# A change to a kernel

A Trainium2 kernel in raw Bass. Each change is traced through the code before it is run; then its result is given, and at the end why.

## The inputs

The reference program's inputs, by name, type and shape:

~~~text
x: float32 [256, 512]
src: int32 [4096]
dst: int32 [4096]
edge_weight: float32 [4096]
L0_gnn_W: float32 [512, 512]
L0_gnn_b: float32 [512]
L0_gnn_diffusion_weights: float32 [4]
L0_ffn_gw1: float32 [512, 256]
L0_ffn_gb1: float32 [256]
L0_ffn_gw2: float32 [256, 8]
L0_ffn_gb2: float32 [8]
L0_ffn_we1: float32 [8, 512, 1024]
L0_ffn_be1: float32 [8, 1024]
L0_ffn_we2: float32 [8, 1024, 512]
L0_ffn_be2: float32 [8, 512]
L1_gnn_weight: float32 [512, 512]
L1_gnn_bias: float32 [512]
L1_ffn_Wr: float32 [8, 512]
L1_ffn_W1: float32 [8, 64, 512]
L1_ffn_W2: float32 [8, 512, 64]
L2_gnn_alpha: float32 [1]
L2_gnn_beta: float32 [1]
L2_gnn_sigma: float32 [1]
L2_ffn_Wg: float32 [512, 16]
L2_ffn_bg: float32 [16]
L2_ffn_We: float32 [16, 512, 512]
L2_ffn_be: float32 [16, 512]
L3_gnn_W: float32 [512, 1024]
L3_gnn_b: float32 [512]
L3_ffn_Wr: float32 [512, 8]
L3_ffn_br: float32 [8]
L3_ffn_W1: float32 [8, 512, 64]
L3_ffn_b1: float32 [8, 64]
L3_ffn_W2: float32 [8, 64, 512]
L3_ffn_b2: float32 [8, 512]
~~~

## The kernel

This version passes the check below. Parts that the changes do not touch are left out, as marked.

~~~python
from contextlib import ExitStack
import concourse.bass as bass
from concourse import mybir
ALU = mybir.AluOpType
ACT = mybir.ActivationFunctionType
F32 = mybir.dt.float32
F32R = mybir.dt.float32r
BF16 = mybir.dt.bfloat16
I32 = mybir.dt.int32
U32 = mybir.dt.uint32
AX_X = mybir.AxisListType.X
P = 128
N = 256
NT = N // P
D = 512
DC = D // P
EDGES = 4096
EC = EDGES // P
EU = 4
HU = 8
EXPERTS = 8
H0 = 1024
HC = H0 // P
LN_EPS = 1e-5
NORM_FLOOR = 1e-12
DIFFUSION_STEPS = 3
SMOOTH_STEPS = 10
GATES2 = 16
def build(nc, x, src, dst, edge_weight, L0_gnn_W, L0_gnn_b, L0_gnn_diffusion_weights, L0_ffn_gw1, L0_ffn_gb1,
# ... lines 30 to 33 left out
    with ExitStack() as ctx:
        def sb(name, shape, dt=F32):
            return ctx.enter_context(nc.sbuf_tensor(name, shape, dt))
        sems = {}
        def sig(name):
            if name not in sems:
                sems[name] = ctx.enter_context(nc.semaphore(name))
            return sems[name]
# ... lines 42 to 44 left out
        GIVEN = {
# ... lines 46 to 55 left out
        def at(stage, name, n):
            given = GIVEN[name]
            return sig(name), n + sum(k for s, k in given.items() if every.index(s) < every.index(stage))
        X = sb("X", [P, NT, D])
# ... lines 60 to 65 left out
        other = halves[:, 1]
        cur = sb("cur", [P, NT, D])
        acc = sb("acc", [P, NT, D])
# ... lines 69 to 89 left out
        spread = sb("spread", [EXPERTS, D])
        edge_i = sb("edge_i", [P, 2, EC], I32)
        edge_f = sb("edge_f", [P, 2, EC])
        ew = sb("ew", [P, EC])
        ew_hi = sb("ew_hi", [P, EC], F32R)
        ew_lo = sb("ew_lo", [P, EC])
        hot_sr = sb("hot_sr", [P, EU, N], F32R)
        hot_dw = sb("hot_dw", [P, EU, 2 * N], F32R)
        cnt = sb("cnt", [P, NT, N])
        adj = sb("adj", [P, NT, N])
        adj_sum = sb("adj_sum", [P, NT])
        adj_inv = sb("adj_inv", [P, NT])
        adj_last = sb("adj_last", [P, NT])
        wgt = sb("wgt", [P, NT, N])
        wgtT = sb("wgtT", [P, NT, N])
        mean_w = sb("mean_w", [P, NT, N])
        deg_inv = sb("deg_inv", [P, N])
        diff_w = sb("diff_w", [P, DIFFUSION_STEPS + 1])
        bias_rows = sb("bias_rows", [70, P])
        bias_cols = sb("bias_cols", [P, 70])
        gb2_b = sb("gb2_b", [P, EXPERTS])
        br_b = sb("br_b", [P, EXPERTS])
        bg_b = sb("bg_b", [P, GATES2])
        be2_sb = sb("be2_sb", [EXPERTS, D])
        b2_sb = sb("b2_sb", [EXPERTS, D])
        b0_b = sb("b0_b", [P, D])
# ... lines 116 to 138 left out
        cw = sb("cw", [P, NT, EXPERTS])
        cwT = sb("cwT", [EXPERTS, N])
        chosen = sb("chosen", [P, NT, EXPERTS], BF16)
        slot = sb("slot", [P, NT, EXPERTS])
        before = sb("before", [P, 4, 4 + EXPERTS])
        plan = sb("plan", [P, 2, EXPERTS], I32)
        off_diag = sb("off_diag", [P, NT, N])
        norm_diag = sb("norm_diag", [P, NT, P])
        cross = supT[:, 0:2, :]
        sim = supT[:, 2:4, :]
        sup = sb("sup", [P, NT, N])
        loopT = sb("loopT", [P, NT, N])
        loop = sb("loop", [P, NT, N])
        loopTs = sb("loopTs", [P, NT, N])
        twoT = sb("twoT", [P, NT, N])
        sc = sb("sc", [P, 16])
        norm = sb("norm", [P, NT])
        r2 = sb("r2", [P, NT])
        rb = sb("rb", [P, NT])
        meanT = sb("meanT", [P, DC])
        pick = sb("pick", [P, 8], U32)
        w0 = sb("w0", [P, DC, D])
# ... lines 161 to 170 left out
        hot_s, hot_d = hots[:, 0], hots[:, 1]
# ... lines 172 to 176 left out
        PS = ctx.enter_context(nc.psum_tensor("PS", [P, 8, 512], F32))
        TR, OUT, SMALL, HID0, HID = 0, 2, 4, 4, 6
        YB, GB = 6, 7
        block = ctx.enter_context(nc.Block())
        @block.sync
        def _(sp):
            def load(to, of, name):
                sp.dma_start(to, of).then_inc(sig(name), 16)
            def load_expert(e, u):
                load(we1_ring[u], L0_ffn_we1[bass.ds(e, 1)].rearrange("a (c p) n -> p (a c) n", p=P), f"ld_we1_slot{u}")
                load(we2_ring[u], L0_ffn_we2[bass.ds(e, 1)].rearrange("a (k p) n -> p (a k) n", p=P), f"ld_we2_slot{u}")
            load(X[:], x.rearrange("(t p) d -> p t d", p=P), "ld_x")
            load(edge_i[:, 0, :], src.rearrange("(p j) -> p j", p=P), "ld_edges")
            load(edge_i[:, 1, :], dst.rearrange("(p j) -> p j", p=P), "ld_edges")
            load(w0[:], L0_gnn_W.rearrange("(c p) n -> p c n", p=P), "ld_w0")
            load(b0_b[:], L0_gnn_b.partition_broadcast(P), "ld_b0")
            load(diff_w[:], L0_gnn_diffusion_weights.partition_broadcast(P), "ld_b0")
            load(bias_rows[0:64, :], L0_ffn_be1.rearrange("e (k p) -> (e k) p", p=P), "ld_bias_rows")
            load(bias_rows[64:66, :], L0_ffn_gb1.rearrange("(k p) -> k p", p=P), "ld_bias_rows")
            load(bias_rows[66:70, :], L3_ffn_b1.rearrange("(a e) f -> a (e f)", a=4), "ld_bias_rows")
            load(gw1[:], L0_ffn_gw1.rearrange("(c p) n -> p c n", p=P), "ld_gate0")
            load(gw2[:], L0_ffn_gw2.rearrange("(c p) n -> p c n", p=P), "ld_gate0")
            load(gb2_b[:], L0_ffn_gb2.partition_broadcast(P), "ld_gate0")
            load(be2_sb[:], L0_ffn_be2, "ld_be2")
            load(ew[:], edge_weight.rearrange("(p j) -> p j", p=P), "ld_ew")
            load_expert(0, 0)
# ... lines 203 to 216 left out
            for c in range(DC):
                load(w2_raw[:, c, :].rearrange("p (e f) -> p e f", e=EXPERTS),
                     L1_ffn_W2[:, c * P:(c + 1) * P, :].rearrange("e p f -> p e f"), "ld_w2_raw")
            sp.wait_ge(sig("counted"), 1)
            load_expert(1, 1)
            with sp.Fori(1, EXPERTS // 2) as g:
# ... lines 223 to 246 left out
        def _(pool):
            g = nc.gpsimd
            g.iota(iota[:], [[1, N]], base=0, channel_multiplier=0,
                   allow_small_or_imprecise_dtypes=True).then_inc(sig("const_iota"), 1)
            g.memset(ident[:], 0.0).then_inc(sig("pool_fill"), 1)
            g.memset(ones[:], 1.0).then_inc(sig("pool_fill"), 1)
# ... lines 253 to 256 left out
            def inverse_std(s):
                for t in range(NT):
                    pool.wait_ge(*at(s, "var", t + 1))
                    g.tensor_scalar(rstd[:, t:t + 1], mv[:, t, 1:2], LN_EPS, None, ALU.add).then_inc(sig("var_eps"), 1)
                    pool.wait_ge(sig("var_eps"), NT * every.index(s) + t + 1)
                    g.tensor_tensor(rstd[:, t:t + 1], rstd[:, t:t + 1], neg_half[:, t:t + 1],
                                    ALU.pow).then_inc(sig("rstd"), 1)
            inverse_std("G0")
            g.iota(iota8[:], [[1, EXPERTS]], base=0, channel_multiplier=0,
                   allow_small_or_imprecise_dtypes=True).then_inc(sig("const_iota"), 1)
            g.memset(ones_b[:], 1.0).then_inc(sig("const_upto"), 1)
            g.memset(before[:], 0.0).then_inc(sig("const_upto"), 1)
            pool.wait_ge(sig("const_upto"), 1)
            g.affine_select(out=upto[:], in_=ones_b[:], compare_op=ALU.is_ge, fill=0.0, base=0,
# ... lines 271 to 280 left out
            for t in range(NT):
                g.affine_select(out=off_diag[:, t, :], in_=off_diag[:, t, :], compare_op=ALU.not_equal, fill=0.0,
                                base=t * P, pattern=[[-1, N]], channel_multiplier=1).then_inc(sig("const_mask"), 1)
            for s in ("F0", "G1", "F1", "G2"):
                inverse_std(s)
            pool.wait_ge(sig("G2_sumsq"), NT)
# ... lines 287 to 292 left out
        def _(dve):
            v = nc.vector
            own = [0]
            def done(ins):
                own[0] += 1
                ins.then_inc(sig("dve_own"), 1)
                dve.wait_ge(sig("dve_own"), own[0])
            def norm_tile(s, t):
                done(v.bn_stats(bn[:, t, :], X[:, t, :]))
                v.bn_aggr(mv[:, t, :], bn[:, t, :]).then_inc(sig("var"), 1)
                dve.wait_ge(*at(s, "rstd", t + 1))
                v.tensor_scalar(xn[:, t, :], X[:, t, :], mv[:, t, 0:1], rstd[:, t:t + 1],
                                ALU.subtract, ALU.mult).then_inc(sig("xn"), 1)
            def top2(s, t, bias, softmax_of_two):
                dve.wait_ge(*at(s, "logits", t + 1))
                of = PS[:, SMALL + t, 0:EXPERTS]
                if bias is None:
                    done(v.tensor_copy(lg[:, t, 0:EXPERTS], of))
                else:
                    done(v.tensor_tensor(lg[:, t, 0:EXPERTS], of, bias[:], ALU.add))
                done(v.max(mx[:, t, :], lg[:, t, 0:EXPERTS]))
                v.tensor_scalar(neg_m[:, t:t + 1], mx[:, t, 0:1], -1.0, None, ALU.mult).then_inc(sig("neg_m"), 1)
                dve.wait_ge(*at(s, "exp", t + 1))
                done(v.reciprocal(rs[:, t:t + 1], sm[:, t:t + 1]))
                done(v.tensor_scalar(sw[:, t, :], ex[:, t, 0:EXPERTS], rs[:, t:t + 1], None, ALU.mult))
                done(v.max(m2[:, t, :], sw[:, t, :]))
                if softmax_of_two:
                    v.tensor_tensor(gap[:, t:t + 1], m2[:, t, 1:2], m2[:, t, 0:1],
                                    ALU.subtract).then_inc(sig("F0_gap"), 1)
                done(v.max_index(ix[:, t, :], m2[:, t, :], sw[:, t, :]))
                done(v.tensor_copy(ixf[:, t, :], ix[:, t, 0:2]))
                if softmax_of_two:
                    done(v.tensor_scalar(chosen[:, t, :], iota8[:], ixf[:, t, 0:1], None, ALU.is_equal))
                    v.scalar_tensor_tensor(chosen[:, t, :], in0=iota8[:], scalar=ixf[:, t, 1:2], in1=chosen[:, t, :],
                                           op0=ALU.is_equal, op1=ALU.add).then_inc(sig("F0_chosen"), 1)
                    dve.wait_ge(sig("F0_gap_exp"), t + 1)
                    done(v.tensor_scalar(pw[:, t, 0:1], gap[:, t:t + 1], 1.0, None, ALU.add))
                    done(v.reciprocal(pw[:, t, 0:1], pw[:, t, 0:1]))
                    done(v.tensor_tensor(pw[:, t, 1:2], pw[:, t, 0:1], gap[:, t:t + 1], ALU.mult))
                    weight = pw
                else:
                    weight = m2
                v.tensor_scalar(cwa[:, t, :], iota8[:], ixf[:, t, 0:1], weight[:, t, 0:1], ALU.is_equal, ALU.mult)
                done(v.tensor_scalar(cwb[:, t, :], iota8[:], ixf[:, t, 1:2], weight[:, t, 1:2],
                                     ALU.is_equal, ALU.mult))
                v.tensor_tensor(cw[:, t, :], cwa[:, t, :], cwb[:, t, :], ALU.add).then_inc(sig("cw"), 1)
            def take_cwT(s, t):
                dve.wait_ge(*at(s, "cwT_ps", t + 1))
                v.tensor_copy(cwT[:, t * P:(t + 1) * P], PS[0:EXPERTS, SMALL + t, 0:P]).then_inc(sig("cwT"), 1)
            def take_support(s):
                dve.wait_ge(*at(s, "supT_ps", 1))
                v.tensor_copy(supT[:, 0:2, :], PS[:, TR, :]).then_inc(sig("supT0"), 1)
            dve.wait_ge(sig("ld_x"), 16)
            for t in range(NT):
                norm_tile("G0", t)
            dve.wait_ge(sig("ld_edges"), 32)
            dve.wait_ge(sig("const_iota"), 1)
            done(v.tensor_copy(edge_f[:], edge_i[:]))
            ends8 = edge_f[:].rearrange("p s (g u) -> p s g u", u=HU)
            hot_s8 = hot_s.rearrange("p (g u) n -> p g u n", u=HU)
            hot_d8 = hot_d.rearrange("p (g u) n -> p g u n", u=HU)
            with dve.Fori(0, EC // HU) as i:
                for u in range(HU):
                    v.tensor_scalar(hot_s8[:, bass.ds(i, 1), u], iota[:], ends8[:, 0, bass.ds(i, 1), u], None,
                                    ALU.is_equal)
                    v.tensor_scalar(hot_d8[:, bass.ds(i, 1), u], iota[:], ends8[:, 1, bass.ds(i, 1), u], None,
                                    ALU.is_equal).then_inc(sig("hot"), 1)
            dve.wait_ge(sig("ld_b0"), 32)
            for t in range(NT):
                dve.wait_ge(sig("G0_h"), t + 1)
                v.tensor_tensor(cur[:, t, :], PS[:, OUT + t, :], b0_b[:], ALU.add).then_inc(sig("G0_cur"), 1)
            dve.wait_ge(sig("counted"), 1)
            for t in range(NT):
                v.tensor_copy(cnt[:, t, :], PS[:, 4 + t, 0:N]).then_inc(sig("cnt"), 1)
            dve.wait_ge(sig("cntT"), 1)
            for t in range(NT):
                ins = v.tensor_tensor(adj[:, t, :], cnt[:, t, :], PS[:, 6 + t, 0:N], ALU.add)
            done(ins)
            for t in range(NT):
                ins = v.tensor_scalar(adj[:, t, :], adj[:, t, :], 1.0, 0.0, ALU.min, ALU.add,
                                      accum_out=adj_sum[:, t:t + 1])
            done(ins)
            for t in range(NT):
                v.tensor_tensor(adj[:, t, t * P:(t + 1) * P], adj[:, t, t * P:(t + 1) * P], ident[:],
                                ALU.add).then_inc(sig("adj"), 1)
            done(v.tensor_scalar(adj_inv[:], adj_sum[:], 1.0, 1.0, ALU.add, ALU.max))
            done(v.reciprocal(adj_inv[:], adj_inv[:]))
            v.tensor_scalar(adj_last[:], adj_inv[:], diff_w[:, DIFFUSION_STEPS:DIFFUSION_STEPS + 1], None, ALU.mult)
            for t in range(NT):
                ins = v.tensor_scalar(acc[:, t, :], cur[:, t, :], diff_w[:, 0:1], None, ALU.mult)
            done(ins)
            for k in range(1, DIFFUSION_STEPS):
                z = (cur, other)[k % 2]
                for t in range(NT):
                    dve.wait_ge(sig("G0_step"), NT * (k - 1) + t + 1)
                    v.tensor_scalar(z[:, t, :], PS[:, (TR, OUT)[k % 2] + t, :], adj_inv[:, t:t + 1], None,
                                    ALU.mult).then_inc(sig("G0_cur"), 1)
                dve.wait_ge(sig("G0_cur"), NT * (k + 1))
                for t in range(NT):
                    ins = v.scalar_tensor_tensor(acc[:, t, :], in0=z[:, t, :], scalar=diff_w[:, k:k + 1],
                                                 in1=acc[:, t, :], op0=ALU.mult, op1=ALU.add)
                done(ins)
            for t in range(NT):
                dve.wait_ge(sig("G0_step"), NT * (DIFFUSION_STEPS - 1) + t + 1)
                done(v.scalar_tensor_tensor(acc[:, t, :], in0=PS[:, (TR, OUT)[DIFFUSION_STEPS % 2] + t, :],
                                            scalar=adj_last[:, t:t + 1], in1=acc[:, t, :], op0=ALU.mult, op1=ALU.add))
                done(v.scalar_tensor_tensor(X[:, t, :], in0=acc[:, t, :], scalar=0.0, in1=X[:, t, :],
                                            op0=ALU.max, op1=ALU.add))
                norm_tile("F0", t)
            dve.wait_ge(sig("bias_ps"), 1)
            v.tensor_copy(bias_cols[:], PS[:, 7, 256:326]).then_inc(sig("bias_cols"), 1)
            dve.wait_ge(sig("ld_gate0"), 48)
            dve.wait_ge(sig("const_iota"), 2)
            for t in range(NT):
                top2("F0", t, gb2_b, True)
            dve.wait_ge(sig("F0_place"), 1)
            place = PS[:, GB, 0:NT * EXPERTS].rearrange("p (t e) -> p t e", t=NT)
            done(v.tensor_tensor(slot[:], place, chosen[:], ALU.mult))
            done(v.tensor_scalar(slot[:], slot[:], -1.0, None, ALU.add))
            def pick_tokens(e):
                for t in range(NT):
                    ins = v.tensor_scalar(pickT[:, t, :], iota[:, 0:P], slot[:, t, bass.ds(e, 1)], None, ALU.is_equal)
                ins.then_inc(sig("F0_pickT"), 1)
            pick_tokens(0)
            done(v.tensor_scalar(before[:, 0, 4:4 + EXPERTS], PS[:, GB, 2 * EXPERTS:3 * EXPERTS], float(P), None,
                                 ALU.is_gt))
            v.tensor_copy(plan[:, 0, :], before[:, 0, 4:4 + EXPERTS])
            done(v.tensor_tensor(before[:, 1, 4:4 + EXPERTS], before[:, 0, 3:3 + EXPERTS],
                                 before[:, 0, 2:2 + EXPERTS], ALU.add))
            for k in range(1, 3):
                done(v.tensor_tensor(before[:, k + 1, 4:4 + EXPERTS], before[:, k, 4:4 + EXPERTS],
                                     before[:, k, 4 - 2 ** k:4 - 2 ** k + EXPERTS], ALU.add))
            v.tensor_copy(plan[:, 1, :], before[:, 3, 4:4 + EXPERTS]).then_inc(sig("F0_plan"), 1)
            dve.wait_ge(sig("ld_ew"), 16)
            done(v.tensor_copy(ew_hi[:], ew[:]))
# ... lines 428 to 431 left out
            def weighted(g):
                for u in range(EU):
                    v.tensor_scalar(hot_sr[:, u, :], iota[:], ends[:, 0, bass.ds(g, 1), u], None, ALU.is_equal)
                    v.tensor_scalar(hot_dw[:, u, 0:N], iota[:], ends[:, 1, bass.ds(g, 1), u],
                                    hi[:, bass.ds(g, 1), u], ALU.is_equal, ALU.mult)
                    v.tensor_scalar(hot_dw[:, u, N:2 * N], iota[:], ends[:, 1, bass.ds(g, 1), u],
                                    lo[:, bass.ds(g, 1), u], ALU.is_equal, ALU.mult).then_inc(sig("hotw"), 1)
            for t in range(NT):
                take_cwT("F0", t)
            for t in range(NT):
                dve.wait_ge(*at("F0", "out", t + 1))
                ins = v.tensor_tensor(X[:, t, :], PS[:, OUT + t, :], X[:, t, :], ALU.add)
            ins.then_inc(sig("F0_added"), 1)
            weighted(0)
            dve.wait_ge(sig("F0_plan"), 1)
            def add_block(e):
                for t in range(NT):
                    ins = v.scalar_tensor_tensor(X[:, t, :], in0=PS[:, OUT + t, :], scalar=cw[:, t, bass.ds(e, 1)],
                                                 in1=X[:, t, :], op0=ALU.mult, op1=ALU.add)
                return ins
            def add_expert(e):
                dve.wait_ge(sig("F0_scattered"), e + 1)
                dve.wait_ge(sig("F0_added"), e + 1)
                add_block(e).then_inc(sig("F0_added"), 1)
            def expert(e, first=False, last=False):
                second = dve.value_load(plan[0:1, 0, bass.ds(e, 1)], min_val=0, max_val=1)
                s = dve.value_load(plan[0:1, 1, bass.ds(e, 1)], min_val=0, max_val=EXPERTS)
                if not last:
                    dve.wait_ge(sig("F0_gath_ps"), e * 2 + 2)
                    pick_tokens(e + 1)
                if not first:
                    add_expert(e - 1)
                dve.wait_ge(sig("F0_y"), e + 1)
                dve.wait_ge(sig("F0_y_hi"), e + 1)
                v.tensor_tensor(y_lo[:], PS[:, YB, :], y_hi[:].bitcast(F32), ALU.subtract).then_inc(sig("F0_y_lo"), 1)
                with dve.If(second > 0):
                    for t in range(NT):
                        ins = v.tensor_scalar(pickT2[:, t, :], iota[:, P:2 * P], slot[:, t, bass.ds(e, 1)], None,
                                              ALU.is_equal)
                    ins.then_inc(sig("second_dve"), 1)
                    dve.wait_ge(sig("second_pe"), s * 5 + 5)
                    dve.wait_ge(sig("F0_added"), e + 1)
                    add_block(e).then_inc(sig("second_dve"), 1)
                    dve.wait_ge(sig("second_dve"), s * 2 + 2)
                    v.memset(touched, 0.0)
                if not last:
                    dve.wait_ge(sig("hotw_used"), e * EU + EU)
                    weighted(e + 1)
# ... lines 480 to 482 left out
            expert(EXPERTS - 1, last=True)
            dve.wait_ge(sig("hotw_used"), EC)
            for t in range(NT):
                ins = v.tensor_copy(wgt[:, t, :], PS[:, TR + t, 0:N])
            done(ins)
            for t in range(NT):
                v.tensor_tensor(wgt[:, t, :], PS[:, TR + t, N:2 * N], wgt[:, t, :], ALU.add).then_inc(sig("wgt"), 1)
            add_expert(EXPERTS - 1)
            dve.wait_ge(sig("F0_added"), EXPERTS + 1)
            for t in range(NT):
                norm_tile("G1", t)
# ... lines 494 to 511 left out
            def small_experts(s, bias):
                top2(s, 0, bias, False)
                take_cwT(s, 0)
                top2(s, 1, bias, False)
                for t in range(NT):
                    if t:
                        take_cwT(s, t)
                    dve.wait_ge(*at(s, "spread", t + 1))
                    dve.wait_ge(*at(s, "act", t + 1))
                    hidden = wide[:, t * DC:(t + 1) * DC, 0:P]
                    v.tensor_tensor(hidden, hidden, PS[:, TR + t, :].rearrange("p (k n) -> p k n", k=DC),
                                    ALU.mult).then_inc(sig("hid"), 1)
# ... lines 524 to 562 left out
            for t in range(NT):
                v.tensor_scalar(acc[:, t, :], xn[:, t, :], rb[:, t:t + 1], None, ALU.mult).then_inc(sig("G2_const"), 1)
            dve.wait_ge(sig("G2_loopT"), NT)
            for t in range(NT):
# ... lines 567 to 569 left out
            for t in range(NT):
                dve.wait_ge(sig("G2_const_ps"), t + 1)
                v.scalar_tensor_tensor(spare[:, t, :], in0=PS[:, OUT + t, :], scalar=r2[:, t:t + 1],
                                       in1=acc[:, t, :], op0=ALU.mult, op1=ALU.add).then_inc(sig("G2_const2"), 1)
            for t in range(NT):
                dve.wait_ge(sig("G2_twoT_ps"), t + 1)
                v.tensor_copy(twoT[:, t, :], PS[:, 4 + t, 0:N]).then_inc(sig("G2_twoT"), 1)
            dve.wait_ge(sig("G2_const2"), NT)
            for t in range(NT):
# ... lines 579 to 624 left out
            for t in range(NT):
                dve.wait_ge(*at("F3", "out", t + 1))
                v.tensor_tensor(X[:, t, :], PS[:, OUT + t, :], X[:, t, :], ALU.add).then_inc(sig("X_final"), 1)
        @block.scalar
        def _(act):
            a = nc.scalar
            def take_transposed(s, t):
                act.wait_ge(*at(s, "xT", t + 1))
                of = PS[:, TR:TR + 2, :].rearrange("p b (c n) -> p (b c) n", c=2)[:, :, t * P:(t + 1) * P]
                a.activation(xnT[:, :, t * P:(t + 1) * P], of, ACT.Copy).then_inc(sig("xnT"), 1)
            def router_exp(s, t, softmax_of_two=False):
                act.wait_ge(*at(s, "neg_m", t + 1))
                a.activation(ex[:, t, 0:EXPERTS], lg[:, t, 0:EXPERTS], ACT.Exp, bias=neg_m[:, t:t + 1],
                             accum_out=sm[:, t:t + 1]).then_inc(sig("exp"), 1)
                if softmax_of_two:
                    act.wait_ge(sig("F0_gap"), t + 1)
                    a.activation(gap[:, t:t + 1], gap[:, t:t + 1], ACT.Exp).then_inc(sig("F0_gap_exp"), 1)
            def take_support(s):
                act.wait_ge(*at(s, "supT_ps", 2))
                a.activation(supT[:, 2:4, :], PS[:, TR + 1, :], ACT.Copy).then_inc(sig("supT1"), 1)
            def activate(s, t, func, bias):
                act.wait_ge(*at(s, "hidden", t + 1))
                if bias:
                    for k in range(DC):
                        ins = a.activation(wide[:, t * DC + k, 0:P], PS[:, HID + t, k * P:(k + 1) * P], func,
                                           bias=bias_cols[:, 66 + k:67 + k])
                else:
                    ins = a.activation(wide[:, t * DC:(t + 1) * DC, 0:P],
                                       PS[:, HID + t, :].rearrange("p (k n) -> p k n", k=DC), func)
                ins.then_inc(sig("act"), 1)
# ... lines 655 to 672 left out
            def take_gathered(e, u):
                act.wait_ge(sig("F0_gath_ps"), e * 2 + 1)
                a.activation(put[:, u, :], PS[:, YB, 0:N], ACT.Copy).then_inc(sig("F0_gath"), 1)
                act.wait_ge(sig("F0_gath_ps"), e * 2 + 2)
                a.activation(gathT, gb, ACT.Copy).then_inc(sig("F0_gath"), 1)
            def expert(g, u, last=False):
                e = g * 2 + u
                second = act.value_load(plans[0:1, 0, bass.ds(g, 1), u], min_val=0, max_val=1)
                s = act.value_load(plans[0:1, 1, bass.ds(g, 1), u], min_val=0, max_val=EXPERTS)
                def gelu(k, bias, name):
                    a.activation(hid0[:, k, :], PS[:, HID0 + k // 4, (k % 4) * P:(k % 4 + 1) * P], ACT.Gelu,
                                 bias=bias).then_inc(sig(name), 1)
# ... lines 685 to 692 left out
                with act.If(second > 0):
                    a.activation(be1_now[:], be1_cols[:, bass.ds(g, 1), u, :], ACT.Copy).then_inc(sig("second_act"), 1)
                    act.wait_ge(sig("second_pe"), s * 5 + 1)
                    a.activation(put2, PS[:, HID0, 0:N], ACT.Copy)
# ... lines 697 to 729 left out
            def take_w3T(k):
                act.wait_ge(sig("w3T_ps"), k + 1)
                a.activation(w3T[:, k, :], PS[:, 4 + k % 4, :], ACT.Copy).then_inc(sig("w3T"), 1)
# ... lines 733 to 751 left out
        def _(pe):
            mm = nc.tensor.matmul
            turn = nc.tensor.transpose
            def transposes(s, t):
                pe.wait_ge(*at(s, "xn", t + 1))
                if t:
                    pe.wait_ge(*at(s, "xnT", t))
                for c in range(DC):
                    ins = turn(PS[:, TR + c // 2, (c % 2) * N + t * P:(c % 2) * N + (t + 1) * P],
                               xn[:, t, c * P:(c + 1) * P], ident[:])
                ins.then_inc(sig("xT"), 1)
            def xnT_ready(s, t):
                pe.wait_ge(*at(s, "xnT", t + 1))
            def project(t, lhsT, w, name="out", more=False, first=True):
                for c in range(DC):
                    ins = mm(PS[:, OUT + t, :], lhsT(c, t), w[:, c, :], start=first and c == 0,
                             stop=not more and c == DC - 1)
                if not more:
                    ins.then_inc(sig(name), 1)
            def of_xnT(c, t):
                return xnT[:, c, t * P:(t + 1) * P]
            def of_supT(c, t):
                return supT[:, c, t * P:(t + 1) * P]
            def of_wide(c, t):
                return wide[:, t * DC + c, 0:P]
            def logits(t, lhsT, w, chunks):
                for c in range(chunks):
                    ins = mm(PS[:, SMALL + t, 0:EXPERTS], lhsT(c, t), w[:, c, :], start=c == 0, stop=c == chunks - 1)
                ins.then_inc(sig("logits"), 1)
            def transpose_cw(s, t):
                pe.wait_ge(*at(s, "cw", t + 1))
                turn(PS[0:EXPERTS, SMALL + t, 0:P], cw[:, t, :], ident[:]).then_inc(sig("cwT_ps"), 1)
            def aggregate(m):
                for c in range(DC):
                    for t in range(NT):
                        ins = mm(PS[:, TR + c // 2, (c % 2) * N:(c % 2 + 1) * N], xn[:, t, c * P:(c + 1) * P], m[:, t, :],
                                 start=t == 0, stop=t == NT - 1)
                    if c % 2 == 1:
                        ins.then_inc(sig("supT_ps"), 1)
            def graph_step(lhsT, z, bank, name, ready):
                for t in range(NT):
                    for k in range(NT):
                        if t == 0:
                            ready(k)
                        ins = mm(PS[:, bank + t, :], lhsT[:, k, t * P:(t + 1) * P], z[:, k, :],
                                 start=k == 0, stop=k == NT - 1)
                    ins.then_inc(sig(name), 1)
            pe.wait_ge(sig("const_ident"), 1)
            for t in range(NT):
                transposes("G0", t)
                xnT_ready("G0", t)
                pe.wait_ge(sig("ld_w0"), 16)
                project(t, of_xnT, w0, "G0_h")
            hot_s8 = hot_s.rearrange("p (g u) n -> p g u n", u=HU)
            hot_d8 = hot_d.rearrange("p (g u) n -> p g u n", u=HU)
            def count_edges(g, n, u, first, last):
                pe.wait_ge(sig("hot"), n)
                for t in range(NT):
                    ins = mm(PS[:, 4 + t, 0:N], hot_s8[:, g, u, t * P:(t + 1) * P],
                             hot_d8[:, g, u, :], start=first, stop=last)
                return ins
            for u in range(HU):
                count_edges(0, u + 1, u, u == 0, False)
            with pe.Fori(1, EC // HU - 1) as i:
                for u in range(HU):
                    pe.wait_ge(sig("hot"), i * HU + (u + 1))
                    for t in range(NT):
                        mm(PS[:, 4 + t, 0:N],
                           hot_s8[:, bass.ds(i, 1), u, t * P:(t + 1) * P].rearrange("p a n -> p (a n)"),
                           hot_d8[:, bass.ds(i, 1), u].rearrange("p a n -> p (a n)"), start=False, stop=False)
            for u in range(HU):
                ins = count_edges(EC // HU - 1, EC - HU + u + 1, u, False, u == HU - 1)
            ins.then_inc(sig("counted"), 1)
            pe.wait_ge(sig("cnt"), NT)
            for t in range(NT):
                for k in range(NT):
                    ins = turn(PS[:, 6 + t, k * P:(k + 1) * P], cnt[:, k, t * P:(t + 1) * P], ident[:])
            ins.then_inc(sig("cntT"), 1)
            pe.wait_ge(sig("adj"), NT)
            for k in range(DIFFUSION_STEPS):
                graph_step(adj, (cur, other)[k % 2], (OUT, TR)[k % 2], "G0_step",
                           lambda j: pe.wait_ge(sig("G0_cur"), NT * k + j + 1))
            pe.wait_ge(sig("ld_w1_raw"), 16)
            for c in range(DC):
                if c >= 2:
                    pe.wait_ge(sig("w1T"), c - 1)
                for k in range(DC):
                    ins = turn(PS[:, 6 + c % 2, k * P:(k + 1) * P], w1_raw[:, k, c * P:(c + 1) * P], ident[:])
# ... lines 840 to 844 left out
            for t in range(NT):
                transposes("F0", t)
                xnT_ready("F0", t)
                for j in range(NT):
                    for c in range(DC):
# ... lines 850 to 852 left out
                pe.wait_ge(sig("F0_gate_act"), NT * (t + 1))
                logits(t, lambda c, t: wide[:, c, t * P:(t + 1) * P], gw2, NT)
            pe.wait_ge(sig("const_upto"), 3)
            pe.wait_ge(sig("F0_chosen"), 1)
            mm(PS[:, GB, 0:EXPERTS], upto[:], chosen[:, 0, :], start=True, stop=True)
            pe.wait_ge(sig("F0_chosen"), 2)
            for k in range(2):
                cols = PS[:, GB, (k + 1) * EXPERTS:(k + 2) * EXPERTS]
                mm(cols, ones_b[:], chosen[:, 0, :], start=True, stop=False)
                ins = mm(cols, (upto, ones_b)[k][:], chosen[:, 1, :], start=False, stop=True)
            ins.then_inc(sig("F0_place"), 1)
            for t in range(NT):
                transpose_cw("F0", t)
            pe.wait_ge(sig("ld_be2"), 16)
            for t in range(NT):
                pe.wait_ge(*at("F0", "cwT", t + 1))
                mm(PS[:, OUT + t, :], cwT[:, t * P:(t + 1) * P], be2_sb[:], start=True, stop=True).then_inc(sig("out"), 1)
            plans = plan[:].rearrange("p a (g u) -> p a g u", u=2)
            def gather(picks):
                for c in range(DC):
                    for t in range(NT):
                        ins = mm(PS[:, GB, c * P:(c + 1) * P], xn[:, t, c * P:(c + 1) * P], picks[:, t, :],
                                 start=t == 0, stop=t == NT - 1)
                return ins
            def turn_picks(bank, picks):
                for t in range(NT):
                    ins = turn(PS[:, bank, t * P:(t + 1) * P], picks[:, t, :], ident[:])
                return ins
            def gather_expert(e):
                pe.wait_ge(sig("F0_pickT"), e + 1)
                turn_picks(YB, pickT).then_inc(sig("F0_gath_ps"), 1)
                gather(pickT).then_inc(sig("F0_gath_ps"), 1)
            def hidden_units(u, tokens, name):
                for k in range(HC):
                    for c in range(DC):
                        ins = mm(PS[:, HID0 + k // 4, (k % 4) * P:(k % 4 + 1) * P],
                                 we1_ring[u][:, c, k * P:(k + 1) * P], tokens[:, c, :], start=c == 0, stop=c == DC - 1)
                    if k % 4 == 3:
                        ins.then_inc(sig(name), 1)
            def scatter(e, u):
                pe.wait_ge(sig("F0_y_hi"), e + 1)
                pe.wait_ge(sig("F0_y_lo"), e + 1)
                pe.wait_ge(sig("F0_added"), e + 1)
                for t in range(NT):
                    for part, of in enumerate((y_hi, y_lo)):
                        ins = mm(PS[:, OUT + t, :], put[:, u, t * P:(t + 1) * P], of[:], start=part == 0, stop=part == 1)
                ins.then_inc(sig("F0_scattered"), 1)
            def expert(g, u, first=False, last=False):
                e = g * 2 + u
                second = pe.value_load(plans[0:1, 0, bass.ds(g, 1), u], min_val=0, max_val=1)
                s = pe.value_load(plans[0:1, 1, bass.ds(g, 1), u], min_val=0, max_val=EXPERTS)
                pe.wait_ge(sig(f"ld_we1_slot{u}"), g * 16 + 16)
                pe.wait_ge(sig("F0_gath"), e * 2 + 2)
                hidden_units(u, gathT, "F0_hidden")
                if not first:
                    pe.wait_ge(sig("hotw"), e * EU + 1)
                    scatter(e - 1, (u + 1) % 2)
                if not last:
                    gather_expert(e + 1)
                    pe.wait_ge(sig("F0_gath"), e * 2 + 3)
                pe.wait_ge(sig(f"ld_we2_slot{u}"), g * 16 + 16)
                for k in range(HC):
                    pe.wait_ge(sig("F0_act"), e * HC + (k + 1))
                    ins = mm(PS[:, YB, :], hid0[:, k, :], we2_ring[u][:, k, :], start=k == 0, stop=k == HC - 1)
                ins.then_inc(sig("F0_y"), 1)
                with pe.If(second > 0):
                    pe.wait_ge(sig("second_dve"), s * 2 + 1)
                    if not last:
                        pe.wait_ge(sig("F0_gath"), e * 2 + 4)
                    turn_picks(HID0, pickT2)
# ... lines 923 to 931 left out
                    pe.wait_ge(sig("second_act"), s * (HC + 3) + (HC + 3))
                    pe.wait_ge(sig("F0_added"), e + 1)
                    for t in range(NT):
                        ins = mm(PS[:, OUT + t, :], put2[:, t * P:(t + 1) * P], y2, start=True, stop=True)
# ... lines 936 to 980 left out
            def small_experts(s, wr, w1, w2, b2):
                def hidden(t):
                    for k in range(DC):
                        for c in range(DC):
                            ins = mm(PS[:, HID + t, k * P:(k + 1) * P], w1[:, c, k * P:(k + 1) * P], of_xnT(c, t),
                                     start=c == 0, stop=c == DC - 1)
                    ins.then_inc(sig("hidden"), 1)
                def spread_weights(t):
                    pe.wait_ge(*at(s, "cwT", t + 1))
                    for k in range(DC):
                        ins = mm(PS[:, TR + t, k * P:(k + 1) * P], spread[:, k * P:(k + 1) * P],
                                 cwT[:, t * P:(t + 1) * P], start=True, stop=True)
                    ins.then_inc(sig("spread"), 1)
# ... lines 994 to 1024 left out
            def transpose_w3(k):
                for c in range(DC):
                    ins = turn(PS[:, 4 + k % 4, c * P:(c + 1) * P], w3_raw[:, c, k * P:(k + 1) * P], ident[:])
                ins.then_inc(sig("w3T_ps"), 1)
# ... lines 1029 to 1032 left out
            pe.wait_ge(sig("G2_loopT"), NT)
            graph_step(loopT, acc, OUT, "G2_const_ps", lambda k: pe.wait_ge(sig("G2_const"), k + 1))
            pe.wait_ge(sig("G2_loop"), NT)
            pe.wait_ge(sig("G2_loopTs"), NT)
# ... lines 1037 to 1043 left out
            for k in range(SMOOTH_STEPS // 2):
                graph_step(twoT, (other, cur)[k % 2] if k else xn, (OUT, TR)[k % 2], "G2_two",
                           lambda j: pe.wait_ge(sig("G2_cur"), NT * (k - 1) + j + 1) if k else None)
            transposes("F2", 0)
            pe.wait_ge(*at("F2", "xn", NT))
# ... lines 1049 to 1088 left out
_INS = ['x', 'src', 'dst', 'edge_weight', 'L0_gnn_W', 'L0_gnn_b', 'L0_gnn_diffusion_weights', 'L0_ffn_gw1',
# ... lines 1090 to 1093 left out
def kernel(**inputs):
# ... lines 1095 to 1100 left out
    for name in _INS:
        a = _np.ascontiguousarray(inputs[name])
        arrays[f"in_{name}_dram"] = a
        args.append(nc.dram_tensor(f"in_{name}_dram", a.shape, _mybir.dt.from_np(a.dtype), kind="ExternalInput").ap())
    args.append(nc.dram_tensor("out_dram", (N, D), F32, kind="ExternalOutput").ap())
# ... lines 1106 to 1109 left out
~~~

## The check

Each version is built for the chip and then run in the instruction-level simulator with its race detector on. The run must end, and the outputs must be finite and agree with the reference within bounds. A version can fail by a data race, a semaphore race, a deadlock, NaN or inf, wrong values, a read of memory that it has not written, or a refusal by the build. The simulator fills memory that was never written with NaN and refuses most reads of bytes that still belong to an earlier tile.

## Change 1, to the kernel above

~~~diff
--- before.py
+++ after.py
@@ -99,7 +99,6 @@
         adj = sb("adj", [P, NT, N])
         adj_sum = sb("adj_sum", [P, NT])
         adj_inv = sb("adj_inv", [P, NT])
-        adj_last = sb("adj_last", [P, NT])
         wgt = sb("wgt", [P, NT, N])
         wgtT = sb("wgtT", [P, NT, N])
         mean_w = sb("mean_w", [P, NT, N])
@@ -151,6 +150,7 @@
         loop = sb("loop", [P, NT, N])
         loopTs = sb("loopTs", [P, NT, N])
         twoT = sb("twoT", [P, NT, N])
+        scaled, scaled2, poly = loop, loopT, twoT
         sc = sb("sc", [P, 16])
         norm = sb("norm", [P, NT])
         r2 = sb("r2", [P, NT])
@@ -185,9 +185,9 @@
             def load_expert(e, u):
                 load(we1_ring[u], L0_ffn_we1[bass.ds(e, 1)].rearrange("a (c p) n -> p (a c) n", p=P), f"ld_we1_slot{u}")
                 load(we2_ring[u], L0_ffn_we2[bass.ds(e, 1)].rearrange("a (k p) n -> p (a k) n", p=P), f"ld_we2_slot{u}")
-            load(X[:], x.rearrange("(t p) d -> p t d", p=P), "ld_x")
             load(edge_i[:, 0, :], src.rearrange("(p j) -> p j", p=P), "ld_edges")
             load(edge_i[:, 1, :], dst.rearrange("(p j) -> p j", p=P), "ld_edges")
+            load(X[:], x.rearrange("(t p) d -> p t d", p=P), "ld_x")
             load(w0[:], L0_gnn_W.rearrange("(c p) n -> p c n", p=P), "ld_w0")
             load(b0_b[:], L0_gnn_b.partition_broadcast(P), "ld_b0")
             load(diff_w[:], L0_gnn_diffusion_weights.partition_broadcast(P), "ld_b0")
@@ -297,12 +297,16 @@
                 own[0] += 1
                 ins.then_inc(sig("dve_own"), 1)
                 dve.wait_ge(sig("dve_own"), own[0])
-            def norm_tile(s, t):
+            def row_stats(t):
                 done(v.bn_stats(bn[:, t, :], X[:, t, :]))
                 v.bn_aggr(mv[:, t, :], bn[:, t, :]).then_inc(sig("var"), 1)
+            def normalise(s, t):
                 dve.wait_ge(*at(s, "rstd", t + 1))
                 v.tensor_scalar(xn[:, t, :], X[:, t, :], mv[:, t, 0:1], rstd[:, t:t + 1],
                                 ALU.subtract, ALU.mult).then_inc(sig("xn"), 1)
+            def norm_tile(s, t):
+                row_stats(t)
+                normalise(s, t)
             def top2(s, t, bias, softmax_of_two):
                 dve.wait_ge(*at(s, "logits", t + 1))
                 of = PS[:, SMALL + t, 0:EXPERTS]
@@ -342,21 +346,26 @@
             def take_support(s):
                 dve.wait_ge(*at(s, "supT_ps", 1))
                 v.tensor_copy(supT[:, 0:2, :], PS[:, TR, :]).then_inc(sig("supT0"), 1)
-            dve.wait_ge(sig("ld_x"), 16)
-            for t in range(NT):
-                norm_tile("G0", t)
             dve.wait_ge(sig("ld_edges"), 32)
             dve.wait_ge(sig("const_iota"), 1)
             done(v.tensor_copy(edge_f[:], edge_i[:]))
             ends8 = edge_f[:].rearrange("p s (g u) -> p s g u", u=HU)
             hot_s8 = hot_s.rearrange("p (g u) n -> p g u n", u=HU)
             hot_d8 = hot_d.rearrange("p (g u) n -> p g u n", u=HU)
-            with dve.Fori(0, EC // HU) as i:
+            def one_hots(i):
                 for u in range(HU):
                     v.tensor_scalar(hot_s8[:, bass.ds(i, 1), u], iota[:], ends8[:, 0, bass.ds(i, 1), u], None,
                                     ALU.is_equal)
                     v.tensor_scalar(hot_d8[:, bass.ds(i, 1), u], iota[:], ends8[:, 1, bass.ds(i, 1), u], None,
                                     ALU.is_equal).then_inc(sig("hot"), 1)
+            one_hots(0)
+            dve.wait_ge(sig("ld_x"), 16)
+            for t in range(NT):
+                row_stats(t)
+            for t in range(NT):
+                normalise("G0", t)
+            with dve.Fori(1, EC // HU) as i:
+                one_hots(i)
             dve.wait_ge(sig("ld_b0"), 32)
             for t in range(NT):
                 dve.wait_ge(sig("G0_h"), t + 1)
@@ -377,25 +386,30 @@
                                 ALU.add).then_inc(sig("adj"), 1)
             done(v.tensor_scalar(adj_inv[:], adj_sum[:], 1.0, 1.0, ALU.add, ALU.max))
             done(v.reciprocal(adj_inv[:], adj_inv[:]))
-            v.tensor_scalar(adj_last[:], adj_inv[:], diff_w[:, DIFFUSION_STEPS:DIFFUSION_STEPS + 1], None, ALU.mult)
-            for t in range(NT):
-                ins = v.tensor_scalar(acc[:, t, :], cur[:, t, :], diff_w[:, 0:1], None, ALU.mult)
+            for t in range(NT):
+                v.tensor_scalar(scaled[:, t, :], adj[:, t, :], adj_inv[:, t:t + 1], None, ALU.mult).then_inc(sig("G0_scaled"), 1)
+            for t in range(NT):
+                v.tensor_scalar(acc[:, t, :], cur[:, t, :], diff_w[:, 0:1], None, ALU.mult)
+                ins = v.tensor_scalar(poly[:, t, :], adj[:, t, :], diff_w[:, 1:2], None, ALU.mult)
             done(ins)
-            for k in range(1, DIFFUSION_STEPS):
-                z = (cur, other)[k % 2]
-                for t in range(NT):
-                    dve.wait_ge(sig("G0_step"), NT * (k - 1) + t + 1)
-                    v.tensor_scalar(z[:, t, :], PS[:, (TR, OUT)[k % 2] + t, :], adj_inv[:, t:t + 1], None,
-                                    ALU.mult).then_inc(sig("G0_cur"), 1)
-                dve.wait_ge(sig("G0_cur"), NT * (k + 1))
-                for t in range(NT):
-                    ins = v.scalar_tensor_tensor(acc[:, t, :], in0=z[:, t, :], scalar=diff_w[:, k:k + 1],
-                                                 in1=acc[:, t, :], op0=ALU.mult, op1=ALU.add)
-                done(ins)
-            for t in range(NT):
-                dve.wait_ge(sig("G0_step"), NT * (DIFFUSION_STEPS - 1) + t + 1)
-                done(v.scalar_tensor_tensor(acc[:, t, :], in0=PS[:, (TR, OUT)[DIFFUSION_STEPS % 2] + t, :],
-                                            scalar=adj_last[:, t:t + 1], in1=acc[:, t, :], op0=ALU.mult, op1=ALU.add))
+            for k in range(2, DIFFUSION_STEPS + 1):
+                for t in range(NT):
+                    dve.wait_ge(sig("G0_power"), NT * (k - 2) + t + 1)
+                    power = PS[:, (TR, HID)[k % 2] + t, 0:N]
+                    if k < DIFFUSION_STEPS:
+                        v.tensor_scalar((scaled, scaled2)[(k - 1) % 2][:, t, :], power, adj_inv[:, t:t + 1], None,
+                                        ALU.mult).then_inc(sig("G0_scaled"), 1)
+                for t in range(NT):
+                    ins = v.scalar_tensor_tensor(poly[:, t, :], in0=PS[:, (TR, HID)[k % 2] + t, 0:N],
+                                                 scalar=diff_w[:, k:k + 1], in1=poly[:, t, :], op0=ALU.mult, op1=ALU.add)
+                    if k == DIFFUSION_STEPS:
+                        ins.then_inc(sig("G0_poly"), 1)
+                if k < DIFFUSION_STEPS:
+                    done(ins)
+            for t in range(NT):
+                dve.wait_ge(sig("G0_step"), t + 1)
+                done(v.scalar_tensor_tensor(acc[:, t, :], in0=PS[:, OUT + t, :], scalar=adj_inv[:, t:t + 1],
+                                            in1=acc[:, t, :], op0=ALU.mult, op1=ALU.add))
                 done(v.scalar_tensor_tensor(X[:, t, :], in0=acc[:, t, :], scalar=0.0, in1=X[:, t, :],
                                             op0=ALU.max, op1=ALU.add))
                 norm_tile("F0", t)
@@ -408,14 +422,13 @@
             dve.wait_ge(sig("F0_place"), 1)
             place = PS[:, GB, 0:NT * EXPERTS].rearrange("p (t e) -> p t e", t=NT)
             done(v.tensor_tensor(slot[:], place, chosen[:], ALU.mult))
+            v.tensor_scalar(before[:, 0, 4:4 + EXPERTS], PS[:, GB, 2 * EXPERTS:3 * EXPERTS], float(P), None, ALU.is_gt)
             done(v.tensor_scalar(slot[:], slot[:], -1.0, None, ALU.add))
             def pick_tokens(e):
                 for t in range(NT):
                     ins = v.tensor_scalar(pickT[:, t, :], iota[:, 0:P], slot[:, t, bass.ds(e, 1)], None, ALU.is_equal)
                 ins.then_inc(sig("F0_pickT"), 1)
             pick_tokens(0)
-            done(v.tensor_scalar(before[:, 0, 4:4 + EXPERTS], PS[:, GB, 2 * EXPERTS:3 * EXPERTS], float(P), None,
-                                 ALU.is_gt))
             v.tensor_copy(plan[:, 0, :], before[:, 0, 4:4 + EXPERTS])
             done(v.tensor_tensor(before[:, 1, 4:4 + EXPERTS], before[:, 0, 3:3 + EXPERTS],
                                  before[:, 0, 2:2 + EXPERTS], ALU.add))
@@ -438,10 +451,6 @@
                                     lo[:, bass.ds(g, 1), u], ALU.is_equal, ALU.mult).then_inc(sig("hotw"), 1)
             for t in range(NT):
                 take_cwT("F0", t)
-            for t in range(NT):
-                dve.wait_ge(*at("F0", "out", t + 1))
-                ins = v.tensor_tensor(X[:, t, :], PS[:, OUT + t, :], X[:, t, :], ALU.add)
-            ins.then_inc(sig("F0_added"), 1)
             weighted(0)
             dve.wait_ge(sig("F0_plan"), 1)
             def add_block(e):
@@ -461,6 +470,11 @@
                     pick_tokens(e + 1)
                 if not first:
                     add_expert(e - 1)
+                else:
+                    for t in range(NT):
+                        dve.wait_ge(*at("F0", "out", t + 1))
+                        ins = v.tensor_tensor(X[:, t, :], PS[:, OUT + t, :], X[:, t, :], ALU.add)
+                    ins.then_inc(sig("F0_added"), 1)
                 dve.wait_ge(sig("F0_y"), e + 1)
                 dve.wait_ge(sig("F0_y_hi"), e + 1)
                 v.tensor_tensor(y_lo[:], PS[:, YB, :], y_hi[:].bitcast(F32), ALU.subtract).then_inc(sig("F0_y_lo"), 1)
@@ -797,40 +811,47 @@
                                  start=k == 0, stop=k == NT - 1)
                     ins.then_inc(sig(name), 1)
             pe.wait_ge(sig("const_ident"), 1)
-            for t in range(NT):
-                transposes("G0", t)
+            hot_s8 = hot_s.rearrange("p (g u) n -> p g u n", u=HU)
+            hot_d8 = hot_d.rearrange("p (g u) n -> p g u n", u=HU)
+            def count_edges(g, first=False, last=False):
+                for u in range(HU):
+                    pe.wait_ge(sig("hot"), g * HU + (u + 1))
+                    for t in range(NT):
+                        ins = mm(PS[:, 4 + t, 0:N],
+                                 hot_s8[:, bass.ds(g, 1), u, t * P:(t + 1) * P].rearrange("p a n -> p (a n)"),
+                                 hot_d8[:, bass.ds(g, 1), u].rearrange("p a n -> p (a n)"),
+                                 start=first and u == 0, stop=last and u == HU - 1)
+                return ins
+            def project_h(t):
                 xnT_ready("G0", t)
                 pe.wait_ge(sig("ld_w0"), 16)
                 project(t, of_xnT, w0, "G0_h")
-            hot_s8 = hot_s.rearrange("p (g u) n -> p g u n", u=HU)
-            hot_d8 = hot_d.rearrange("p (g u) n -> p g u n", u=HU)
-            def count_edges(g, n, u, first, last):
-                pe.wait_ge(sig("hot"), n)
-                for t in range(NT):
-                    ins = mm(PS[:, 4 + t, 0:N], hot_s8[:, g, u, t * P:(t + 1) * P],
-                             hot_d8[:, g, u, :], start=first, stop=last)
-                return ins
-            for u in range(HU):
-                count_edges(0, u + 1, u, u == 0, False)
+            count_edges(0, first=True)
+            for t in range(NT):
+                transposes("G0", t)
+            project_h(0)
             with pe.Fori(1, EC // HU - 1) as i:
-                for u in range(HU):
-                    pe.wait_ge(sig("hot"), i * HU + (u + 1))
-                    for t in range(NT):
-                        mm(PS[:, 4 + t, 0:N],
-                           hot_s8[:, bass.ds(i, 1), u, t * P:(t + 1) * P].rearrange("p a n -> p (a n)"),
-                           hot_d8[:, bass.ds(i, 1), u].rearrange("p a n -> p (a n)"), start=False, stop=False)
-            for u in range(HU):
-                ins = count_edges(EC // HU - 1, EC - HU + u + 1, u, False, u == HU - 1)
-            ins.then_inc(sig("counted"), 1)
+                count_edges(i)
+            project_h(1)
+            count_edges(EC // HU - 1, last=True).then_inc(sig("counted"), 1)
             pe.wait_ge(sig("cnt"), NT)
             for t in range(NT):
                 for k in range(NT):
                     ins = turn(PS[:, 6 + t, k * P:(k + 1) * P], cnt[:, k, t * P:(t + 1) * P], ident[:])
             ins.then_inc(sig("cntT"), 1)
             pe.wait_ge(sig("adj"), NT)
-            for k in range(DIFFUSION_STEPS):
-                graph_step(adj, (cur, other)[k % 2], (OUT, TR)[k % 2], "G0_step",
-                           lambda j: pe.wait_ge(sig("G0_cur"), NT * k + j + 1))
+            for k in range(2, DIFFUSION_STEPS + 1):
+                of = (scaled, scaled2)[k % 2]
+                for t in range(NT):
+                    for j in range(NT):
+                        if t == 0:
+                            pe.wait_ge(sig("G0_scaled"), NT * (k - 2) + j + 1)
+                        ins = mm(PS[:, (TR, HID)[k % 2] + t, 0:N], adj[:, j, t * P:(t + 1) * P], of[:, j, :],
+                                 start=j == 0, stop=j == NT - 1)
+                    ins.then_inc(sig("G0_power"), 1)
+            pe.wait_ge(sig("G0_cur"), NT)
+            pe.wait_ge(sig("G0_poly"), NT)
+            graph_step(poly, cur, OUT, "G0_step", lambda j: None)
             pe.wait_ge(sig("ld_w1_raw"), 16)
             for c in range(DC):
                 if c >= 2:
@@ -863,10 +884,6 @@
             ins.then_inc(sig("F0_place"), 1)
             for t in range(NT):
                 transpose_cw("F0", t)
-            pe.wait_ge(sig("ld_be2"), 16)
-            for t in range(NT):
-                pe.wait_ge(*at("F0", "cwT", t + 1))
-                mm(PS[:, OUT + t, :], cwT[:, t * P:(t + 1) * P], be2_sb[:], start=True, stop=True).then_inc(sig("out"), 1)
             plans = plan[:].rearrange("p a (g u) -> p a g u", u=2)
             def gather(picks):
                 for c in range(DC):
@@ -907,6 +924,12 @@
                 if not first:
                     pe.wait_ge(sig("hotw"), e * EU + 1)
                     scatter(e - 1, (u + 1) % 2)
+                else:
+                    pe.wait_ge(sig("ld_be2"), 16)
+                    for t in range(NT):
+                        pe.wait_ge(*at("F0", "cwT", t + 1))
+                        mm(PS[:, OUT + t, :], cwT[:, t * P:(t + 1) * P], be2_sb[:], start=True,
+                           stop=True).then_inc(sig("out"), 1)
                 if not last:
                     gather_expert(e + 1)
                     pe.wait_ge(sig("F0_gath"), e * 2 + 3)
~~~

### Trace

**1. The diff, hunk by hunk.**
- `adj_last` goes. `scaled, scaled2, poly` become names for `loop, loopT, twoT`.
- Sync queue: the edge loads precede `ld_x`.
- `norm_tile` is split into `row_stats` and `normalise` (`var`, `rstd`, `xn`).
- Vector: `one_hots(0)` precedes the statistics of both tiles, and the loop covers 1..3 (`hot`).
- Vector diffusion: the graph polynomial is built from banks TR (0,1) and HID (6,7), with `G0_scaled`, `G0_power`, `G0_poly`, `G0_step`.
- The `is_gt` read of bank GB (7) moves above `slot - 1`.
- The Vector add of the F0 bias output moves into `expert(first)`.
- Tensor: counting group 0 comes first, `project_h` is split, and the diffusion matmuls are new.
- Tensor: the `be2_sb` matmuls into OUT (2,3), with the waits on `ld_be2` and `cwT`, move into `expert(first)` after `hidden_units`.

**2. Start of Vector and Tensor.** EC = 32 and HU = 8 give four groups. `one_hots(0)` brings `hot` to 8, and groups 1, 2, 3 bring it to 16, 24, 32. Tensor waits 1..8, then `i * 8 + u + 1` for i = 1, 2, then 25..32. Could the split projection hang? Tensor needs only group 0 before the G0 transposes, and Vector goes on to `row_stats` and `normalise` without needing Tensor. `project_h(1)` follows the loop, whose groups Vector makes before it waits for `G0_h`. No cycle is present. `start=first and u == 0` is true only for the first product in each of banks 4 and 5. The transposes (banks 0,1) and projections (banks 2,3) use other banks, so their flags do not clear the count's bits.

**3. Normalisation.** `row_stats(0)` and `row_stats(1)` bring `var` to 1 and 2. GpSimd waits 1, then 2, and gives `rstd` 1, 2. `normalise` reads `mv[:, t]` behind `rstd` t+1, which is reached only through `var` t+1. The same chain orders the aggregate write before its read. `edge_f` is read after `done(...)`, and X after `ld_x`.

**4. Algebra of the diffusion.** `adj` is the symmetric A = min(C + C^T, 1) + I, and R is diag(`adj_inv`). First `scaled` = RA and `poly` = w1 A. Trip k = 2: Tensor waits `G0_scaled` 1, 2 and writes A R A into banks 0,1, giving `G0_power` 1, 2. Vector writes `scaled2` = R A R A (`G0_scaled` 3, 4) and adds w2 A R A. Trip k = 3: `of` is `scaled2`, the waits are 3, 4, the result goes to banks 6,7, `G0_power` reaches 4, and w3 is added. `poly` is symmetric, so its use as `lhsT` gives poly times cur. The last factor `adj_inv` and w0 cur complete the original sum. The values agree apart from rounding.

**5. Hazards in those banks.** Are banks 0,1 free at k = 2? ACT's copies of them are behind `xnT_ready("G0", 1)` in `project_h(1)`. Banks 6,7 held the transposed counts; Vector's reads of them precede `adj`, for which Tensor waits. The later w1 transposes reuse 6,7, but `pe.wait_ge(sig("G0_poly"), NT)` comes after both last reads. OUT was read for `cur` before `G0_cur` reached 2, which is waited for. `poly` between k = 2 and k = 3 has a `done`. `acc` is covered by the `done` on the following `poly` instruction. New operands are FP32 in SBUF, or one PSUM input, all legal. Hidden waits on the lowered final counts of `G0_step` or `G0_cur` cannot be checked.

**6. The moved `is_gt`.** It reads GB before `F0_pickT` is raised, so it is earlier than the first gather's permission. Its output in `before` is read after the `done` on the later `slot` instruction, and the read stays behind `F0_place`. This move tightens the order.

**7. The waits removed with the be2 block.** `SMALL, HID0 = 4, 4`. `transpose_cw` writes `PS[0:EXPERTS, SMALL + t, 0:P]`, that is partitions 0..7, columns 0..127 of banks 4 and 5. Vector reads those bytes in `take_cwT("F0", t)`. Before, Tensor waited for `cwT` t+1 for both tiles ahead of every expert, so both reads were finished.

Now expert 0 issues `hidden_units(u, gathT, "F0_hidden")` first. With k = 0 it writes `PS[:, HID0 + 0, 0:128]`, with k = 4 `PS[:, HID0 + 1, 0:128]`: all 128 partitions, so exactly the bytes holding the transposed weights. The `cwT` wait is reached only in the new `else` after it.

**8. Does another wait cover this?** The printed waits ahead are `ld_we1_slot0` at 16 and `F0_gath` at 2. `F0_gath` comes from ACT's `take_gathered`, which depends on `F0_gath_ps`, which depends on `F0_pickT` at 1. Vector raises `F0_pickT` in `pick_tokens(0)`. It then forms the plan, raises `F0_plan`, waits for `ld_ew`, splits the weights, and only then runs `take_cwT`. Even a wait on `F0_plan` ahead of the value loads would be satisfied before the reads. The printed `hotw` wait, raised after `take_cwT`, stands only in the `if not first` branch. The call site of expert 0 is left out; no printed line supplies the missing order.

So Tensor may write banks 4 and 5 while Vector has yet to read, or is reading, `cwT`. The Trainium skill's PSUM page says that engines on one bank and quadrant are not arbitrated and must be guarded by semaphore. Late reads would also take hidden units as expert weights, but the missing order comes first.

**9. Rest of the move.** The `out` increments and Vector's `else` match. In expert 0 Vector waits `F0_gath_ps` 2 from the call before `expert`, then `out`; Tensor supplies it after `hidden_units`, and `take_cwT` precedes Vector's `expert`. No deadlock. The first scatter waits `F0_added` 1, so OUT stays guarded.

**10. Weighing.** The diffusion rewrite is consistent in values, counts and banks. The be2 move dropped the only printed guard between Vector's reads of banks 4,5 and the first hidden-unit writes. The forecast is a reported data race on PSUM between `take_cwT("F0", ...)` and expert 0's `hidden_units`, with a small chance that an unseen wait closes it.

Verdict before the run: it fails with a data race (chance of passing: 8 in 100).

### Result

The version failed with a data race.

~~~text
PsumBankConflict: PSUM bank conflict (core 0): PE WRITE(PS) and the earlier DVE READ(PS) both use PSUM bank 4, partitions 0-31, and nothing orders them: the earlier instruction is DVE instruction #153 and engine PE is only synchronized with DVE instructions through #150.
Prior Instruction I-655 : DVE TensorCopy wait:S[cwT_ps]>=1 out=[dt.float32@cwT_set:[[256, 8], [1, 128]]] in=[dt.float32@PS_set+2048:[[4096, 8], [1, 128]]]  update:S[cwT]++1
Current Instruction I-2212 :  PE Matmult wait:S[F0_gath]>=2 out=[dt.float32@PS_set+2048:[[4096, 128], [1, 128]]] in=[dt.float32@wide_set+1024:[[2048, 128], [1, 128]], dt.float32@ring_set:[[16384, 128], [1, 128]]] start_tensor_calc=True stop_tensor_calc=False tile_size=(128, 128) tile_position=(0, 0) 
~~~

## Trying a fix

Steps 7 and 8 found this fault. DVE #153, with `cwT_ps` at 1, is `take_cwT("F0", 0)` reading bank 4; the Matmult waiting for `F0_gath` at 2 opens expert 0's `hidden_units`. PE is synchronized with DVE only through #150. Tile 1 has the same gap in bank 5.

~~~diff
--- before.py
+++ after.py
@@ -921,4 +921,6 @@
                 pe.wait_ge(sig(f"ld_we1_slot{u}"), g * 16 + 16)
                 pe.wait_ge(sig("F0_gath"), e * 2 + 2)
+                if first:
+                    pe.wait_ge(*at("F0", "cwT", NT))
                 hidden_units(u, gathT, "F0_hidden")
                 if not first:
~~~

The wait for both F0 counts of `cwT` puts both Vector copies before the first write to banks 4 and 5, while the `be2_sb` products stay after `hidden_units`. Vector reaches `take_cwT` before its own `expert`, needing only the transposes already issued and the loads, so no cycle appears. The count is that of the later per-tile wait. What remains is a second fault behind the first, in the moved bias add or in left-out lines. Chance of passing: 88 in 100.

The patched version passed the check.

The run confirms that the added wait lets this version pass in the simulator, diffusion rewrite included; the patched version was not run on a chip. The patch cures the fault and leaves the `be2_sb` products behind `hidden_units`. It gives up a possible overlap: k = 0..3 write only bank 4, yet also wait for the read of bank 5. The per-tile `cwT` wait in the `else` is now redundant.

## Why change 1 failed

The rule comes from the message: two engines on one PSUM bank and the same group of 32 partitions need an order between them, and the Trainium skill's PSUM page asks for a semaphore there. Before the change, `pe.wait_ge(*at("F0", "cwT", t + 1))` stood ahead of every expert and protected both banks.

The results on a chip could be harmed (not run there): by that page an overlap raises an error and mostly gives wrong read data.

The trace in hindsight. The forecast was right, by the real cause. Step 7 decided it, by listing the wait that left with the `be2_sb` block; step 8 closed the substitutes `F0_gath`, `F0_plan` and `hotw`.

Step 7 has one false phrase: "exactly the bytes holding the transposed weights". The writes cover partitions 0..127, the weights only 0..7; the overlap stands.

Step 9's "from the call before `expert`" rests on left-out lines, as does the doubt in steps 8 and 10 about an unseen wait. The message settles that doubt.

To carry over. When a block of matmuls moves later on Tensor, list the waits that move with it and check whether work now ahead of them writes a PSUM bank and 32-partition quadrant that another engine's read or write, acknowledged by those waits, may still be using.
